# A change to a kernel

A Trainium2 kernel in Tile. Each change is traced through the code before it is run; then its result is given, and at the end why.

## The inputs

The reference program's inputs, by name, type and shape:

~~~text
x: float32 [16, 1024, 64]
adj: float32 [16, 1024, 1024]
nodemask: bool [16, 1024]
L0_gnn_W1: float32 [64, 128]
L0_gnn_b1: float32 [128]
L0_gnn_W2: float32 [128, 64]
L0_gnn_b2: float32 [64]
L2_gnn_W_qkv: float32 [1536, 64]
L2_gnn_W_proj: float32 [64, 512]
L2_gnn_b_proj: float32 [64]
L2_gnn_W_gamma: float32 [2, 64]
L2_gnn_b_gamma: float32 [2]
L3_gnn_weight: float32 [64, 64]
L3_gnn_bias: float32 [64]
~~~

## The kernel

This version passes the check below. Parts that the changes do not touch are left out, as marked.

~~~python
from contextlib import ExitStack
import concourse.bass as bass
import concourse.tile as tile
from concourse import mybir
from concourse._compat import with_exitstack
from concourse.masks import make_identity
F32 = mybir.dt.float32
BF = mybir.dt.bfloat16
HP = mybir.dt.float16
I32 = mybir.dt.int32
I16 = mybir.dt.int16
U8 = mybir.dt.uint8
AF = mybir.ActivationFunctionType
OP = mybir.AluOpType
AX = mybir.AxisListType
PSUM = bass.MemoryType.PSUM
DRAM = bass.MemoryType.DRAM
P = 128
# ... lines 19 to 21 left out
NQ = 6
NBK = 64
BKW = 16
# ... lines 25 to 28 left out
def tile_preln_adj_stack(
# ... lines 30 to 32 left out
    adj: bass.AP,
# ... lines 34 to 37 left out
    b2: bass.AP,
    WqkvT: bass.AP,
    WprojT: bass.AP,
# ... lines 41 to 46 left out
):
    nc = tc.nc
    B, N, D = x.shape
    C = N // P
    H = 8
    HD = W1.shape[1]
    NH = N // 512
    NG = D // 8
    SCALE = float(D) ** -0.5
# ... lines 56 to 71 stand in the diff
        return scrp.tile(list(shape), dt, name=name)
    scr_i = sc("scr_i", (P, 5, P), I32)
    scr_f = sc("scr_f", (P, 3, P))
    identf = const.tile([P, P], F32, name="identf")
    make_identity(nc, identf)
    ident = const.tile([P, P], BF, name="ident")
    nc.vector.tensor_copy(ident, identf)
    identh = const.tile([P, P], HP, name="identh")
    nc.vector.tensor_copy(identh, identf)
    rev_i = sc("rev_i", (P, N), I32)
    nc.gpsimd.iota(rev_i, pattern=[[1, N]], base=0, channel_multiplier=0)
    rev_a = sc("rev_a", (P, N), I32)
    rev_b = sc("rev_b", (P, N), I32)
    nc.vector.memset(rev_a, 0)
    for b_ in range(N.bit_length() - 1):
        up = N.bit_length() - 2 - 2 * b_
        nc.vector.tensor_scalar(
            rev_b, rev_i, 1 << b_, abs(up), op0=OP.bitwise_and,
# ... lines 90 to 97 stand in the diff
    nc.gpsimd.iota(fmp_i, pattern=[[1, P]], base=0, channel_multiplier=-1)
    fmp = scr_f[:, 0, :]
    nc.vector.tensor_copy(fmp, fmp_i)
    dif_k = const.tile([P, P], BF, name="dif_k")
    nc.vector.scalar_tensor_tensor(dif_k, fmp, 2.0, identf, op0=OP.is_equal, op1=OP.subtract)
    nc.vector.tensor_scalar(dif_k, dif_k, KHI, None, op0=OP.mult)
    nc.vector.memset(dif_k[:, 0:2], 0.0)
    less_h = const.tile([P, P], HP, name="less_h")
    nc.vector.tensor_scalar(less_h, identf, -LOW, None, op0=OP.mult)
# ... lines 107 to 111 left out
    sel_w = const.tile([P, 2, 2 * BKW], HP, name="sel_w")
    nc.vector.tensor_scalar(par_i, prow_i, 1, None, op0=OP.bitwise_and)
    par = const.tile([P, 2], F32, name="par")
    nc.vector.tensor_copy(par[:, 1:2], par_i[:, 0:1])
    nc.vector.tensor_scalar(par[:, 0:1], par[:, 1:2], -1.0, 1.0, op0=OP.mult, op1=OP.add)
    for c2 in range(2):
        cols = slice(c2 * BKW, (c2 + 1) * BKW)
        for i, w in enumerate((1.0, LOW)):
            nc.vector.tensor_scalar(
                sel_w[:, i, cols], fcol_i[:, :BKW], 0.0, w, op0=OP.mult, op1=OP.add
            )
            nc.vector.tensor_scalar(sel_w[:, i, cols], sel_w[:, i, cols], par[:, c2 : c2 + 1], None, op0=OP.mult)
    def bits_reversed(x, bits, n, name):
        r, u = sc(name + "_r", (P, n), I32), sc(name + "_u", (P, n), I32)
# ... lines 126 to 138 left out
    fpl = sc("fpl", (P, P), I32)
    nc.vector.tensor_scalar(fpl, fcol_i, 15, None, op0=OP.bitwise_and)
    fplr = bits_reversed(fpl, 4, P, "fpl")
    ppl = sc("ppl", (P, P), I32)
# ... lines 143 to 145 left out
    nc.vector.tensor_tensor(same, pblk, fblk, OP.is_equal)
    to30 = const.tile([P, 1], I32, name="to30")
    nc.vector.tensor_scalar(to30, pplr[:, 0:1], -1.0, 30.0, op0=OP.mult, op1=OP.add)
    tri = scr_f[:, 2, :]
    nc.vector.tensor_tensor(tri, pplr, fplr, OP.is_le)
    nc.vector.tensor_tensor(tri, tri, same, OP.mult)
    nc.vector.tensor_scalar(tri, tri, 0.5, None, op0=OP.mult)
    nth = const.tile([P, P], BF, name="nth")
    nc.vector.scalar_tensor_tensor(nth, identf, -32.0, tri, op0=OP.mult, op1=OP.add)
    less_k = const.tile([P, P], BF, name="less_k")
    nc.vector.tensor_scalar(less_k, identf, -1.0 / KHI, None, op0=OP.mult)
    sel_t = const.tile([P, 2, 32], F32, name="sel_t")
    nc.vector.memset(sel_t, 0.0)
    for i in range(2):
        nc.vector.tensor_tensor(sel_t[:, i, 8 * i : 8 * i + 8], pblk[:, 0:8], fcol_i[:, 0:8], OP.is_equal)
    sel_c = const.tile([P, 2 * (D - 8) + 8], F32, name="sel_c")
    nc.vector.memset(sel_c, 0.0)
    nc.vector.tensor_scalar(pblk, prow_i, 7, None, op0=OP.bitwise_and)
    nc.vector.tensor_tensor(sel_c[:, D - 8 : D], pblk[:, 0:8], fcol_i[:, 0:8], OP.is_equal)
    tab_d = const.tile([P, 2, P], F32, name="tab_d")
    fbk = sc("fbk", (P, P), I32)
    nc.vector.tensor_scalar(fbk, fcol_i, 1, None, op0=OP.logical_shift_right)
    pbk = sc("pbk", (P, P), I32)
    nc.vector.tensor_scalar(pbk, prow_i, 63, None, op0=OP.bitwise_and)
    pbkr = bits_reversed(pbk, 6, P, "pbk")
    for e in range(2):
        nc.vector.tensor_tensor(tab_d[:, e, :], fbk, pbkr, OP.is_equal)
    nc.vector.tensor_scalar(pbkr, pbkr, 1.0, None, op0=OP.add)
    fnx = sc("fnx", (P, P))
    nc.vector.tensor_tensor(fnx, fbk, pbkr, OP.is_equal)
    nc.vector.tensor_scalar(pbk, prow_i, 6, None, op0=OP.logical_shift_right)
    for e in range(2):
        nc.vector.tensor_tensor(tab_d[:, e, :], tab_d[:, e, :], fnx, OP.subtract)
# ... lines 179 to 184 stand in the diff
    nc.vector.tensor_copy(iota_b.rearrange("p b s -> p (b s)"), fbk)
    one_i = const.tile([P, 1], I32, name="one_i")
    nc.vector.memset(one_i, 1)
    mid_c = const.tile([P, 2], F32, name="mid_c")
    nc.vector.memset(mid_c[:, 0:1], MID)
    nc.vector.memset(mid_c[:, 1:2], MID * LOW)
    sel_q = const.tile([P, NQ, 2 * BKW], BF, name="sel_q")
    for q in range(NQ):
        nc.vector.tensor_scalar(
            sel_q[:, q, :], prow_i[:, : 2 * BKW], float(q), KHI, op0=OP.is_equal, op1=OP.mult
        )
    q_half = const.tile([P, 2], I32, name="q_half")
    nc.vector.tensor_scalar(q_half[:, 0:1], prow_i[:, 0:1], 1, None, op0=OP.logical_shift_right)
    nc.vector.tensor_scalar(q_half[:, 1:2], prow_i[:, 0:1], 1, None, op0=OP.bitwise_and)
    q_tau = const.tile([P, 1], F32, name="q_tau")
    nc.vector.tensor_scalar(q_tau, q_half[:, 0:1], 1.0, None, op0=OP.add)
    q_add = const.tile([P, 1], F32, name="q_add")
    nc.vector.tensor_scalar(q_add, q_half[:, 1:2], 3.0, None, op0=OP.mult)
    r_tau = const.tile([P, 1], F32, name="r_tau")
    w_one = const.tile([P, 1], F32, name="w_one")
    w_frac = const.tile([P, 1], F32, name="w_frac")
    rq_i = const.tile([P, 3], I32, name="rq_i")
    rq_f = const.tile([P, 3], F32, name="rq_f")
# ... lines 208 to 211 left out
    nc.vector.tensor_scalar(rq_f[:, 0:1], rq_i[:, 1:2], 4.0, rq_i[:, 0:1], op0=OP.mult, op1=OP.add)
# ... lines 213 to 215 left out
    for q in range(NQ):
        wt = TAUW[q // 2]
        for dst, val in (
            (r_tau, q // 2 + 1.0), (w_one, (1 - q % 2) * wt), (w_frac, (2 * (q % 2) - 1) * wt / 4)
        ):
            nc.vector.tensor_scalar(
                rq_f[:, 1:2], rq_f[:, 0:1], float(q), val, op0=OP.is_equal, op1=OP.mult
            )
            nc.vector.tensor_tensor(dst, dst, rq_f[:, 1:2], OP.add)
    at = const.tile([P, C, NBK + 1, 2], BF, name="at")
    nc.vector.memset(at, 0.0)
    w1 = const.tile([P, HD], F32, name="w1")
    for s in range(2):
        nc.sync.dma_start(w1[s * D : (s + 1) * D, :], W1)
    w2 = const.tile([HD, D], F32, name="w2")
# ... lines 231 to 240 stand in the diff
    nc.sync.dma_start(w3, W3)
    def row(src, n, name):
        t = const.tile([P, n], F32, name=name)
        nc.sync.dma_start(t, src.rearrange("(o n) -> o n", o=1).to_broadcast([P, n]))
        return t
    b2r = row(b2, D, "b2r")
    bpr = row(b_proj, D, "bpr")
    bgr = row(b_gamma, 2, "bgr")
# ... lines 249 to 259 stand in the diff
    def bc(ap, shape):
# ... lines 261 to 267 stand in the diff
        nc.vector.tensor_scalar(mean, mean, 1.0 / D, None, op0=OP.mult)
# ... lines 269 to 275 stand in the diff
        sd = small("sd", [P, C])
        act(sd, ve, AF.Sqrt)
        r = small("r", [P, C])
        nc.vector.reciprocal(r, sd)
        e = small("e", [P, C])
        nc.vector.tensor_tensor(e, r, r, OP.mult)
        nc.vector.tensor_tensor(e, e, ve, OP.mult)
# ... lines 283 to 322 stand in the diff
            nc.vector.tensor_scalar(
                do, m, float(T_THRESH), mask[:, b * C + c : b * C + c + 1], op0=OP.is_gt, op1=OP.mult
            )
            mi = small("mi", [P, 1], I32)
            nc.vector.tensor_scalar(mi, m, 1.0, None, op0=OP.add)
            nc.vector.tensor_scalar(mi, mi, 1, None, op0=OP.logical_shift_right)
# ... lines 329 to 349 stand in the diff
        steps = []
        for l in range(L):
            for k in range(l, -1, -1):
                steps.append((l, k))
        half = N // 2
        def sides(X, l, k):
            st = 1 << (L - 1 - k)
            v = X.rearrange("p (u two s) -> p u two s", two=2, s=st)
            lo, hi = v[:, :, 0, :], v[:, :, 1, :]
            return lo, (hi[:, ::-1, :] if k == l else hi), hi
        def like(X, k):
# ... lines 361 to 384 stand in the diff
        back = [fetch(i) for i in range(last, last - 3, -1)]
        for n in range(len(steps) - 1, -1, -1):
            l, k = steps[n]
            if n % 2 == 1 or n == len(steps) - 1:
# ... lines 389 to 430 stand in the diff
                )
            nc.vector.tensor_scalar(m1[:, t * 512 : (t + 1) * 512], pm, -1.0, None, op0=OP.add)
# ... lines 433 to 447 stand in the diff
        nc.vector.tensor_scalar(coef, nr, w_frac, w_one, op0=OP.mult, op1=OP.add)
# ... lines 449 to 462 stand in the diff
                    df[:, :, c2, :, e], pd[:, :, :, c2].rearrange("p q c -> p c q"),
                    par[:, c2 : c2 + 1], None, op0=OP.mult,
                )
        tab = sb.tile([P, 3, D // 2, 2 * BKW], BF, tag="tab", bufs=1, name="tab")
        df = df.rearrange("p c s q e -> p (c s q e)")
        for i in range(3):
            part = tab[:, i].rearrange("p c k -> p (c k)")
            nc.vector.tensor_copy(part, df)
            if i < 2:
                nc.vector.tensor_tensor(df, df, part, OP.subtract)
        return tab
    def pair_weights(c0, bk, pw):
# ... lines 475 to 495 stand in the diff
            nc.vector.tensor_scalar(c1[:, pp, :], c1[:, pp, :], -MID, None, op0=OP.add)
        late = None
        for pp in range(4):
# ... lines 499 to 513 stand in the diff
            act(c1[:, pp, :], pw_, AF.Identity, bias=mid_c[:, 0:1], scale=1.0 / LOW)
            late = (pp, pw_)
            yield None
        low_part(*late)
        yield None
    def picks(s, bk, pw, valid, tab, krow, kmod, coef, hT):
        weights = {}
        steps = [(g, t, q) for g in range(NG) for t in range(NH) for q in range(NQ)]
        tables = {}
        def make(g, t):
            gen = group(g, t, bk, pw, valid, weights)
            tables[g, t] = next(gen)
# ... lines 526 to 581 stand in the diff
            state[n] = [pz, vs]
# ... lines 583 to 608 stand in the diff
                nc.vector.tensor_tensor(hT[rows, hs], hT[rows, hs], acc[rows, :], OP.add)
        last = len(steps)
        for n in range(last + 2):
            if n < last:
                compare(n)
                if steps[n][2] == 0 and n + NQ < last:
                    coming = make(*steps[n + NQ][:2])
            if 0 <= n - 1 < last:
                bits(n - 1)
# ... lines 618 to 632 stand in the diff
                )
# ... lines 634 to 808 stand in the diff
]
_TRANSPOSED = ("L2_gnn_W_qkv", "L2_gnn_W_proj", "L2_gnn_W_gamma")
def kernel(**inputs):
# ... lines 812 to 814 left out
    from concourse import mybir as _mybir
    from concourse.bass_utils import run_bass_kernel_spmd as _run
    nc = _bacc.Bacc("TRN2", target_bir_lowering=False, num_devices=1)
    arrays, args = {}, []
    for name in _INS:
# ... lines 820 to 826 left out
        args.append(nc.dram_tensor(f"in_{name}_dram", a.shape, _mybir.dt.from_np(a.dtype), kind="ExternalInput").ap())
    shape = tuple(inputs["x"].shape)
    args.append(nc.dram_tensor("out_0_dram", shape, _mybir.dt.float32, kind="ExternalOutput").ap())
# ... lines 830 to 833 left out
~~~

## The check

Each version is built for the chip and then run in the instruction-level simulator with its race detector on. The run must end, and the outputs must be finite and agree with the reference within bounds. A version can fail by a data race, a semaphore race, a deadlock, NaN or inf, wrong values, a read of memory that it has not written, or a refusal by the build. The simulator fills memory that was never written with NaN and refuses most reads of bytes that still belong to an earlier tile. Tile gives a tile its slot at its first write; tiles of one tag take their slots in the order in which the code first writes them, while other ready work may be reordered; a deadlock over slots is found when the kernel is built.

## Change 1, to the kernel above

~~~diff
--- before.py
+++ after.py
@@ -56,16 +56,24 @@
     const = ctx.enter_context(tc.tile_pool(name="const", bufs=1))
     dram = ctx.enter_context(tc.tile_pool(name="dram", bufs=2, space=DRAM))
     ps = ctx.enter_context(tc.tile_pool(name="ps", bufs=1, space=PSUM))
-    def t4(name, shape=(P, N), dt=F32):
-        return sb.tile(list(shape), dt, tag="t4", bufs=8, name=name)
-    def t2(name, shape=(P, 512), dt=F32):
-        return sb.tile(list(shape), dt, tag="t2", bufs=6, name=name)
-    def small(name, shape, dt=F32, bufs=4):
+    def a4(name, shape=(P, N), dt=F32):
+        return sb.tile(list(shape), dt, tag="a4", bufs=5, name=name)
+    def tb(name, shape, dt):
+        return sb.tile(list(shape), dt, tag="tb", bufs=6, name=name)
+    def a2(name, shape=(P, 512), dt=F32):
+        return sb.tile(list(shape), dt, tag="a2", bufs=5, name=name)
+    def pa(name, shape=(P, 512), dt=F32):
+        return ps.tile(list(shape), dt, tag="pa", bufs=5, name=name)
+    def b4(name, shape=(P, N), dt=F32):
+        return sb.tile(list(shape), dt, tag="b4", bufs=2, name=name)
+    def b2_(name, shape=(P, 512), dt=F32):
+        return sb.tile(list(shape), dt, tag="b2", bufs=3, name=name)
+    def pb(name, shape=(P, 512), dt=F32):
+        return ps.tile(list(shape), dt, tag="pb", bufs=1, name=name)
+    def pb2(name, shape=(P, N), dt=F32):
+        return ps.tile(list(shape), dt, tag="pb2", bufs=1, name=name)
+    def small(name, shape, dt=F32, bufs=3):
         return sb.tile(list(shape), dt, tag="s_" + name, bufs=bufs, name=name)
-    def wk(name, shape=(P, 512), dt=F32):
-        return ps.tile(list(shape), dt, tag="wk", bufs=2, name=name)
-    def mm(name, shape=(P, 512), dt=F32):
-        return ps.tile(list(shape), dt, tag="mm", bufs=6, name=name)
     scr = ctx.enter_context(ExitStack())
     scrp = scr.enter_context(tc.tile_pool(name="scr", bufs=1))
     def sc(name, shape=(P, P), dt=F32):
@@ -90,8 +98,10 @@
             op1=OP.logical_shift_left if up >= 0 else OP.logical_shift_right,
         )
         nc.vector.tensor_tensor(rev_a, rev_a, rev_b, OP.bitwise_or)
-    rev = const.tile([P, N], HP, name="rev")
+    rev = sc("rev", (P, N), HP)
     nc.vector.tensor_copy(rev, rev_a)
+    rev_d = dram.tile([P, N], HP, name="rev_d")
+    nc.sync.dma_start(rev_d, rev)
     not_i = const.tile([P, P], BF, name="not_i")
     nc.vector.tensor_scalar(not_i, identf, -1.0, 1.0, op0=OP.mult, op1=OP.add)
     fmp_i = scr_i[:, 0, :]
@@ -179,6 +189,8 @@
         ph_ = sc("ph_", (P, P))
         nc.vector.tensor_scalar(ph_, pbk, float(e), None, op0=OP.is_equal)
         nc.vector.tensor_tensor(tab_d[:, e, :], tab_d[:, e, :], ph_, OP.mult)
+    ones_f = const.tile([P, 1], F32, name="ones_f")
+    nc.vector.memset(ones_f, 1.0)
     ones = const.tile([P, P], BF, name="ones")
     nc.vector.memset(ones, 1.0)
     iota_b = const.tile([P, NBK, 2], BF, name="iota_b")
@@ -231,10 +243,16 @@
     nc.sync.dma_start(w2, W2)
     b1c = const.tile([HD, 1], F32, name="b1c")
     nc.sync.dma_start(b1c, b1.rearrange("(h o) -> h o", o=1))
-    wqkv = const.tile([D, 3 * H * D], F32, name="wqkv")
-    nc.sync.dma_start(wqkv, WqkvT)
-    wproj = const.tile([P, 4, D], F32, name="wproj")
-    nc.sync.dma_start(wproj, WprojT.rearrange("(k p) o -> p k o", p=P))
+    wqkv = const.tile([P, 3 * H * D], F32, name="wqkv")
+    nc.sync.dma_start(wqkv[:D, :], WqkvT)
+    nc.sync.dma_start(wqkv[D:, : H * D], WqkvT[:, : H * D])
+    wproj = const.tile([P, 4, 2, D], F32, name="wproj")
+    nc.vector.memset(wproj, 0.0)
+    for e in range(2):
+        rows = slice(e * D, (e + 1) * D)
+        nc.sync.dma_start(
+            wproj[rows, :, e, :], WprojT.rearrange("(k p) o -> p k o", p=P)[rows]
+        )
     wg = const.tile([D, 2], F32, name="wg")
     nc.sync.dma_start(wg, WgT)
     w3 = const.tile([D, D], F32, name="w3")
@@ -249,11 +267,11 @@
     b3r = row(b3, D, "b3r")
     scr.close()
     sb = ctx.enter_context(tc.tile_pool(name="sb", bufs=1))
-    mk_u = t2("mk_u", (B * C, P), U8)
+    mk_u = a2("mk_u", (B * C, P), U8)
     nc.sync.dma_start(mk_u, nodemask.rearrange("b (c p) -> (b c) p", p=P))
-    mk_f = t2("mk_f", (B * C, P))
+    mk_f = a2("mk_f", (B * C, P))
     nc.vector.tensor_scalar(mk_f, mk_u, 0.0, None, op0=OP.not_equal)
-    mk_p = wk("mk_p", (P, B * C))
+    mk_p = pa("mk_p", (P, B * C))
     nc.tensor.transpose(mk_p, mk_f, identf[: B * C, : B * C])
     mask = const.tile([P, B * C], F32, name="mask")
     nc.vector.tensor_copy(mask, mk_p)
@@ -261,7 +279,7 @@
         return ap.to_broadcast(list(shape))
     def act(out_, in_, func=AF.Copy, **kw):
         nc.scalar.activation(out_, in_, func, **kw)
-    def norm_relu(xr, h):
+    def norm_relu(xr, h, t2):
         sh = [P, C, D]
         mean = small("mean", [P, C])
         nc.vector.tensor_reduce(mean, xr, AX.X, OP.add)
@@ -269,7 +287,7 @@
         d = t2("d", (P, C, D))
         nc.vector.tensor_tensor(d, xr, bc(mean[:, :, None], sh), OP.subtract)
         sq = t2("sq", (P, C, D))
-        nc.gpsimd.tensor_tensor(sq, d, d, OP.mult)
+        act(sq, d, AF.Square)
         ve = small("ve", [P, C])
         nc.vector.tensor_reduce(ve, sq, AX.X, OP.add)
         nc.vector.tensor_scalar(ve, ve, 1.0 / D, EPS, op0=OP.mult, op1=OP.add)
@@ -283,40 +301,33 @@
         nc.vector.tensor_scalar(e, e, -0.5, 1.5, op0=OP.mult, op1=OP.add)
         nc.vector.tensor_tensor(r, r, e, OP.mult)
         nc.vector.scalar_tensor_tensor(h, d, 0.0, bc(r[:, :, None], sh), op0=OP.max, op1=OP.mult)
-    def to_cols(h, name):
-        hT = sb.tile([D, N], F32, tag="hT", bufs=1, name=name)
+    def to_cols(h, hT, rows):
+        n = h.shape[2]
         for s in range(NH):
-            pt = mm("pt", (D, 4, P))
+            pt = pb("pt", (n, 4, P))
             for c in range(4):
                 nc.tensor.transpose(pt[:, c, :], h[:, 4 * s + c, :], identf)
-            nc.vector.tensor_copy(hT[:, s * 512 : (s + 1) * 512], pt.rearrange("d c p -> d (c p)"))
-        return hT
-    def adj_cols(ad, name):
-        aT = t4(name, (P, C, P))
-        for s in range(2):
-            pt = mm("pa")
-            pt = pt.rearrange("p (c i) -> p c i", c=4)
-            for c in range(4):
-                j = 4 * s + c
-                nc.tensor.transpose(pt[:, c, :], ad[:, j * P : (j + 1) * P], identf)
-            if s:
-                nc.vector.tensor_copy(aT[:, 4:8, :], pt)
-            else:
-                nc.scalar.copy(aT[:, 0:4, :], pt)
+            nc.scalar.copy(hT[rows, s * 512 : (s + 1) * 512], pt[rows].rearrange("d c p -> d (c p)"))
+    def chunk_cols(ad, name):
+        aT = sb.tile([P, C, P], F32, tag="bt", bufs=2, name=name)
+        pt = pb2("pcols", (P, C, P))
+        for j in range(C):
+            nc.tensor.transpose(pt[:, j, :], ad[:, j * P : (j + 1) * P], identf)
+        nc.scalar.copy(aT, pt)
         return aT
     def adj_rows(b, c):
-        ad = sb.tile([P, N], F32, tag="adj", bufs=4, name="ad")
+        ad = sb.tile([P, N], F32, tag="adj", bufs=3, name="ad")
         nc.sync.dma_start(ad, adj[b, c * P : (c + 1) * P, :])
         return ad
     def dilate(b):
-        keep = sb.tile([P, C, N], BF, tag="big", bufs=2, name="keep")
+        keeps = [tb("keep", (P, 2, N), BF) for _ in range(C // 2)]
         valid = sb.tile([P, C, N], BF, tag="valid", bufs=1, name="valid")
         for c in range(C):
             blk = slice(c * P, (c + 1) * P)
-            nb = t2("nb", (P, N), BF)
+            nb = sb.tile([P, N], BF, tag="cw", bufs=9, name="nb")
             nc.vector.tensor_scalar(nb, adj_rows(b, c), 0.0, None, op0=OP.is_gt)
             nc.vector.tensor_tensor(nb[:, blk], nb[:, blk], not_i, OP.mult)
-            cum = t4("cum")
+            cum = a4("cum")
             nc.vector.tensor_tensor_scan(cum, nb, nb, 0.0, OP.add, OP.max)
             m = cum[:, N - 1 : N]
             do = small("do", [P, 1])
@@ -329,21 +340,22 @@
             sk = small("sk", [P, 2])
             nc.vector.tensor_copy(sk[:, 0:1], mi)
             nc.vector.tensor_scalar(sk[:, 1:2], mi, 2.0, None, op0=OP.mult)
-            a = t2("a", (P, N), BF)
+            a = sb.tile([P, N], BF, tag="cw", bufs=9, name="a")
             nc.vector.tensor_scalar(a, cum, sk[:, 0:1], None, op0=OP.is_equal)
             nc.vector.scalar_tensor_tensor(a, cum, sk[:, 1:2], a, op0=OP.is_equal, op1=OP.add)
-            rem = t2("rem", (P, N), BF)
+            rem = sb.tile([P, N], BF, tag="cw", bufs=9, name="rem")
             nc.vector.scalar_tensor_tensor(rem, a, do, nb, op0=OP.mult, op1=OP.mult)
-            nc.vector.tensor_scalar(keep[:, c, :], rem, -1.0, 1.0, op0=OP.mult, op1=OP.add)
+            nc.vector.tensor_scalar(keeps[c // 2][:, c % 2, :], rem, -1.0, 1.0, op0=OP.mult, op1=OP.add)
             nc.vector.tensor_tensor(nb, nb, rem, OP.subtract)
             nc.vector.tensor_tensor(nb[:, blk], nb[:, blk], ident, OP.add)
-            pt = mm("pv", (P, C, P), BF)
+            pt = pa("pv", (P, C, P), BF)
             for j in range(C):
                 nc.tensor.transpose(pt[:, j, :], nb[:, j * P : (j + 1) * P], ident)
             nc.scalar.copy(valid[:, :, blk], pt)
+            yield 8.0
         for j in range(C):
-            nc.vector.tensor_tensor(valid[:, j, :], valid[:, j, :], keep[:, j, :], OP.mult)
-        return valid
+            nc.vector.tensor_tensor(valid[:, j, :], valid[:, j, :], keeps[j // 2][:, j % 2, :], OP.mult)
+        yield valid
     def ranks(V):
         L = N.bit_length() - 1
         F = V
@@ -361,24 +373,25 @@
             return X.rearrange("p (u s) -> p u s", s=1 << (L - 1 - k))
         md = dram.tile([(len(steps) + 1) // 2, P, 2, half], HP, name="md")
         for n, (l, k) in enumerate(steps):
-            G = sb.tile([P, N], F32, tag="t4", bufs=8, name="sv")
+            G = sb.tile([P, N], F32, tag="a4", bufs=5, name="sv")
             lo, hi, _ = sides(F, l, k)
             olo, _, ohi = sides(G, l, k)
             if n % 2 == 0:
-                m = sb.tile([P, 2, half], HP, tag="cw", bufs=10, name="sm")
+                m = sb.tile([P, 2, half], HP, tag="cw", bufs=9, name="sm")
             nc.vector.tensor_tensor(like(m[:, n % 2, :], k), lo, hi, OP.is_gt)
             nc.vector.tensor_tensor(olo, lo, hi, OP.min)
             nc.vector.tensor_tensor(ohi, lo, hi, OP.max)
             if n % 2 == 1 or n == len(steps) - 1:
                 nc.sync.dma_start(md[n // 2, :, : n % 2 + 1, :], m[:, : n % 2 + 1, :])
             F = G
-            yield None
+            yield 1.6
         vs = dram.tile([P, N], F32, name="vs_d")
         nc.sync.dma_start(vs, F)
-        R = rev
+        R = sb.tile([P, N], HP, tag="v", bufs=7, name="rev")
+        nc.sync.dma_start(R, rev_d)
         last = (len(steps) - 1) // 2
         def fetch(i):
-            m = sb.tile([P, 2, half], HP, tag="cw", bufs=10, name="sb")
+            m = sb.tile([P, 2, half], HP, tag="cw", bufs=9, name="sb")
             w = min(2, len(steps) - 2 * i)
             nc.sync.dma_start(m[:, :w, :], md[i, :, :w, :])
             return m
@@ -389,42 +402,42 @@
                 m = back.pop(0)
                 if n // 2 >= 3:
                     back.append(fetch(n // 2 - 3))
-            G = sb.tile([P, N], HP, tag="ob", bufs=5, name="sr")
+            G = sb.tile([P, N], HP, tag="v", bufs=7, name="sr")
             lo, _, hi = sides(R, l, k)
             olo, ohi, _ = sides(G, l, k)
-            d = sb.tile([P, half], HP, tag="d1", bufs=4, name="sd")
+            d = sb.tile([P, half], HP, tag="d1", bufs=2, name="sd")
             nc.vector.tensor_tensor(like(d, k), hi, lo, OP.subtract)
             nc.vector.tensor_tensor(d, d, m[:, n % 2, :], OP.mult)
             nc.vector.tensor_tensor(olo, lo, like(d, k), OP.add)
             nc.vector.tensor_tensor(ohi, hi, like(d, k), OP.subtract)
             R = G
-            yield None
-        pt = mm("pr", (P, C, P), HP)
+            yield 1.6
+        pt = pa("pr", (P, C, P), HP)
         for j in range(C):
             nc.tensor.transpose(pt[:, j, :], R[:, j * P : (j + 1) * P], identh)
-        rs = t2("rs", (P, C, P), HP)
+        rs = a2("rs", (P, C, P), HP)
         nc.scalar.copy(rs, pt)
         rk = dram.tile([P, C, P], HP, name="rk_d")
         nc.sync.dma_start(rk, rs)
         yield rk, vs
     def places(rk):
-        ri = t2("ri", (P, C, D), I32)
+        ri = a2("ri", (P, C, D), I32)
         nc.vector.tensor_copy(ri, rk)
-        bi = t2("bi", (P, C, D), I32)
+        bi = a2("bi", (P, C, D), I32)
         nc.vector.tensor_scalar(bi, ri, 4, None, op0=OP.logical_shift_right)
         bk = sb.tile([P, C, D], BF, tag="bk", bufs=1, name="bk")
         nc.vector.tensor_copy(bk, bi)
-        ti = t2("ti", (P, C, D), I32)
+        ti = a2("ti", (P, C, D), I32)
         nc.vector.tensor_scalar(ti, ri, 15, None, op0=OP.bitwise_and)
-        tj = t2("tj", (P, C, D), I32)
+        tj = a2("tj", (P, C, D), I32)
         nc.vector.tensor_tensor(tj, bc(one_i[:, :, None], [P, C, D]), ti, OP.logical_shift_left)
         pw = sb.tile([P, C, D], BF, tag="pw", bufs=1, name="pw")
         nc.vector.tensor_copy(pw, tj)
         return bk, pw
     def positions(valid):
-        m1 = t4("m1", dt=I16)
+        m1 = a4("m1", dt=I16)
         for t in range(NH):
-            pm = wk("pm")
+            pm = pa("pm")
             for j in range(C):
                 nc.tensor.matmul(
                     pm, ones, valid[:, j, t * 512 : (t + 1) * 512], start=j == 0, stop=j == C - 1
@@ -433,15 +446,15 @@
         krow = sb.tile([P, NQ, N], I16, tag="krow", bufs=1, name="krow")
         for ti in range(3):
             for up in range(2):
-                n = t4("n", dt=I16)
+                n = a4("n", dt=I16)
                 nc.vector.tensor_scalar(n, m1, ti + 1.0, 3.0 * up, op0=OP.mult, op1=OP.add)
                 nc.vector.tensor_scalar(krow[:, 2 * ti + up, :], n, 2, None, op0=OP.logical_shift_right)
-        n6 = t4("n6", dt=I16)
+        n6 = a4("n6", dt=I16)
         nc.vector.tensor_scalar(n6, m1, q_tau, q_add, op0=OP.mult, op1=OP.add)
         nc.vector.tensor_scalar(n6, n6, 2, 15, op0=OP.logical_shift_right, op1=OP.bitwise_and)
         kmod = sb.tile([P, N], BF, tag="kmod", bufs=1, name="kmod")
         nc.vector.tensor_copy(kmod, n6)
-        nr = t4("nr", dt=I16)
+        nr = a4("nr", dt=I16)
         nc.vector.tensor_scalar(nr, m1, r_tau, None, op0=OP.mult)
         nc.vector.tensor_scalar(nr, nr, 3, None, op0=OP.bitwise_and)
         coef = sb.tile([P, N], BF, tag="coef", bufs=1, name="coef")
@@ -449,14 +462,14 @@
         return krow, kmod, coef
     def sorted_table(s, vs):
         rows = slice(s * D, (s + 1) * D)
-        u = t4("u", (P, 8, D))
-        pt = mm("put", (P, 8, D))
+        u = a4("u", (P, 8, D))
+        pt = pa("put", (P, 8, D))
         for q in range(8):
             nc.tensor.transpose(pt[:, q, :], vs[rows, q * P : (q + 1) * P], identf[rows, rows])
         nc.scalar.copy(u, pt)
-        df = t4("df", (P, D // 2, 2, 8, 2))
+        df = a4("df", (P, D // 2, 2, 8, 2))
         for e in range(2):
-            pd = mm("pd", (P, 8, D // 2, 2))
+            pd = pa("pd", (P, 8, D // 2, 2))
             nc.tensor.matmul(pd, tab_d[:, e, :], u, start=True, stop=True)
             for c2 in range(2):
                 nc.vector.tensor_scalar(
@@ -475,21 +488,20 @@
         sh = [P, C, NBK, 2]
         ib = bc(iota_b[:, None, :, :], sh)
         b_ = bc(bk[:, :, None, c0 : c0 + 2], sh)
-        cw = sb.tile(sh, BF, tag="cw", bufs=10, name="cw")
+        cw = sb.tile(sh, BF, tag="cw", bufs=9, name="cw")
         nc.vector.tensor_tensor(cw, ib, b_, OP.is_gt)
-        eq = t2("eq", sh, BF)
+        eq = a2("eq", sh, BF)
         nc.vector.tensor_tensor(eq, ib, b_, OP.is_equal)
         nc.vector.tensor_tensor(at[:, :, 1:, :], eq, bc(pw[:, :, None, c0 : c0 + 2], sh), OP.mult)
-        dw = sb.tile(sh, BF, tag="cw", bufs=10, name="dw")
+        dw = sb.tile(sh, BF, tag="cw", bufs=9, name="dw")
         nc.vector.tensor_tensor(dw, at[:, :, 1:, :], at[:, :, :NBK, :], OP.subtract)
         return cw, dw
     def group(g, t, bk, pw, valid, weights):
         hs = slice(t * 512, (t + 1) * 512)
-        tb = sb.tile([P, 3, 4, 512], I16, tag="big", bufs=2, name="tb")
-        yield tb
-        cum = tb[:, 0]
-        c1 = tb[:, 1].bitcast(HP)
-        c0 = tb[:, 2].bitcast(HP)
+        cum = tb("cum", (P, 4, 512), I16)
+        c1 = tb("c1", (P, 4, 512), HP)
+        c0 = tb("c0", (P, 4, 512), HP)
+        yield cum, c1, c0
         def low_part(pp, pw_):
             nc.tensor.matmul(pw_, less_h, c1[:, pp, :], start=False, stop=True, skip_group_check=True)
             act(c0[:, pp, :], pw_, AF.Identity, bias=mid_c[:, 1:2])
@@ -499,15 +511,15 @@
             if t == 0:
                 weights[pp] = pair_weights(8 * g + 2 * pp, bk, pw)
             cw, dw = (w.rearrange("p c b s -> p c (b s)") for w in weights[pp])
-            pc = wk("pc")
+            pc = pa("pc")
             for j in range(C):
                 nc.tensor.matmul(pc, cw[:, j, :], valid[:, j, hs], start=j == 0, stop=j == C - 1)
             nc.scalar.copy(cum[:, pp, :], pc)
-            cm = sb.tile([P, 512], I16, tag="d1", bufs=4, name="cm")
+            cm = sb.tile([P, 512], I16, tag="d1", bufs=2, name="cm")
             nc.vector.tensor_scalar(cm, cum[:, pp, :], 15, 0x4300, op0=OP.bitwise_and, op1=OP.bitwise_or)
             if late is not None:
                 low_part(*late)
-            pw_ = wk("pword")
+            pw_ = pa("pword")
             for j in range(C):
                 nc.tensor.matmul(pw_, dw[:, j, :], valid[:, j, hs], start=j == 0, stop=False, skip_group_check=True)
             nc.tensor.matmul(pw_, dif_k, cm.bitcast(BF), start=False, stop=False, skip_group_check=True)
@@ -526,56 +538,56 @@
             return gen
         coming = make(0, 0)
         for _ in coming:
-            pass
+            yield 4.0
         coming = iter(())
         state = {}
         vs_of = {}
         def compare(n):
             g, t, q = steps[n]
             hs = slice(t * 512, (t + 1) * 512)
-            tb = tables[g, t]
-            le = sb.tile([P, 4, 512], HP, tag="t4", bufs=8, name="le")
+            cum, c1, c0 = tables[g, t]
+            le = a4("le", (P, 4, 512), HP)
             nc.vector.tensor_tensor(
-                le, tb[:, 0], bc(krow[:, q : q + 1, hs], [P, 4, 512]), OP.is_le
+                le, cum, bc(krow[:, q : q + 1, hs], [P, 4, 512]), OP.is_le
             )
-            pa = sb.tile([P, 4, 512], HP, tag="t4", bufs=8, name="pa")
-            nc.vector.tensor_tensor(pa, le, tb[:, 2].bitcast(HP), OP.mult)
-            pb = sb.tile([P, 4, 512], HP, tag="t4", bufs=8, name="pb")
-            nc.vector.tensor_tensor(pb, le, tb[:, 1].bitcast(HP), OP.mult)
-            val = mm("val")
+            wa = a4("wa", (P, 4, 512), HP)
+            nc.vector.tensor_tensor(wa, le, c0, OP.mult)
+            wb = a4("wb", (P, 4, 512), HP)
+            nc.vector.tensor_tensor(wb, le, c1, OP.mult)
+            val = pa("val")
             for i in range(3):
                 for pp in range(4):
                     nc.tensor.matmul(
                         val[32 * pp : 32 * pp + 32, :], tab[:, i, 4 * g + pp, :], le[:, pp, :],
                         start=i == 0, stop=i == 2, tile_position=(0, 32 * pp),
                     )
-            vs = t2("vs")
+            vs = a2("vs")
             nc.scalar.copy(vs, val)
-            prep = mm("prep")
+            prep = pa("prep")
             for i in range(3):
                 for pp in range(4):
                     w, r = (
-                        (sel_q[:, q, :], kmod[:, hs]), (sel_w[:, 0, :], pa[:, pp, :]),
-                        (sel_w[:, 1, :], pb[:, pp, :]),
+                        (sel_q[:, q, :], kmod[:, hs]), (sel_w[:, 0, :], wa[:, pp, :]),
+                        (sel_w[:, 1, :], wb[:, pp, :]),
                     )[i]
                     nc.tensor.matmul(
                         prep[32 * pp : 32 * pp + 32, :], w, r, start=i == 0, stop=i == 2,
                         tile_position=(0, 32 * pp),
                     )
-            wi = t2("wi", dt=I32)
+            wi = a2("wi", dt=I32)
             nc.scalar.copy(wi, prep)
             state[n] = [wi, vs]
         def bits(n):
             wi, vs = state[n]
-            bit = t2("bit", dt=I32)
+            bit = a2("bit", dt=I32)
             nc.vector.tensor_scalar(
                 bit, wi, to30, 0x40000000, op0=OP.logical_shift_left, op1=OP.bitwise_and
             )
-            kap = t2("kap", dt=I32)
+            kap = a2("kap", dt=I32)
             nc.vector.tensor_scalar(
                 kap, wi, 0xF0000, 0x4B000000, op0=OP.bitwise_and, op1=OP.bitwise_or
             )
-            pz = mm("pz")
+            pz = pa("pz")
             up = lambda x: x.bitcast(BF).rearrange("p (n two) -> p n two", two=2)[:, :, 1]
             nc.tensor.matmul(pz, nth, up(bit), start=True, stop=False)
             nc.tensor.matmul(pz, less_k, up(kap), start=False, stop=True)
@@ -583,26 +595,24 @@
         def value(n):
             g, t, q = steps[n]
             pz, vs = state.pop(n)
-            v = sb.tile([P, 512], F32, tag="ob", bufs=5, name="v")
+            v = sb.tile([P, 512], F32, tag="v", bufs=7, name="v")
             nc.vector.scalar_tensor_tensor(v, pz, -191.0, vs, op0=OP.is_equal, op1=OP.mult)
             vs_of[q] = v
-            if q == 3:
-                vs_of["sum"] = mm("agg")
-            if q == 3 or q == NQ - 1:
-                agg = vs_of["sum"]
-                for i in range(4 if q == 3 else 2):
-                    h = q // 4
+            if q == NQ - 1:
+                agg = pa("agg")
+                for q_ in range(NQ):
+                    h, i = divmod(q_, 4)
                     nc.tensor.matmul(
-                        agg[32 * i : 32 * i + 32, :], sel_t[:, h, :], vs_of.pop(4 * h + i),
+                        agg[32 * i : 32 * i + 32, :], sel_t[:, h, :], vs_of.pop(q_),
                         start=h == 0, stop=h == 1 or i > 1, tile_position=(0, 32 * i),
                         skip_group_check=True,
                     )
             if q == NQ - 1:
                 hs = slice(t * 512, (t + 1) * 512)
-                w = t2("w")
+                w = a2("w")
                 nc.vector.tensor_tensor(w, agg, coef[:, hs], OP.mult)
                 rows = slice(s * D, (s + 1) * D)
-                acc = mm("acc")
+                acc = pa("acc")
                 nc.tensor.matmul(
                     acc[rows, :], sel_c[:, D - 8 - 8 * g : 2 * D - 8 - 8 * g], w, start=True, stop=True
                 )
@@ -618,15 +628,16 @@
             next(coming, None)
             if 0 <= n - 2:
                 value(n - 2)
+            yield 6.0
     def ranked(b):
-        h = sb.tile([P, C, 2, D], F32, tag="t4", bufs=8, name="h0")
+        h = a4("h0", (P, C, 2, D))
         for s in range(2):
-            xr = t2("x0", (P, C, D))
+            xr = a2("x0", (P, C, D))
             nc.sync.dma_start(xr, x[b + s].rearrange("(c p) d -> p c d", p=P))
-            norm_relu(xr, h[:, :, s, :])
-        V = t4("sv0")
+            norm_relu(xr, h[:, :, s, :], a2)
+        V = a4("sv0")
         for s in range(NH):
-            pt = mm("pt0", (P, 4, P))
+            pt = pa("pt0", (P, 4, P))
             for c in range(4):
                 nc.tensor.transpose(
                     pt[:, c, :], h[:, 4 * s + c].rearrange("p s d -> p (s d)"), identf
@@ -634,175 +645,202 @@
             nc.scalar.copy(V[:, s * 512 : (s + 1) * 512], pt.rearrange("d c p -> d (c p)"))
         hd = dram.tile([P, N], F32, name="h_d")
         nc.sync.dma_start(hd, V)
-        yield None
+        yield 10.0
         for r in ranks(V):
-            if r is None:
-                yield None
+            if isinstance(r, float):
+                yield r
         yield (hd,) + r
-    def layer0(b, xr, h_d, rk_d, vs_d):
+    def layer0(b, h_d, rk_d, vs_d):
         s = b % 2
         rows = slice(s * D, (s + 1) * D)
+        for valid in dilate(b):
+            if isinstance(valid, float):
+                yield valid
         hT = sb.tile([P, N], F32, tag="hT", bufs=1, name="h0T")
         nc.sync.dma_start(hT[rows, :], h_d[rows, :])
-        rk = t2("rk", (P, C, D), HP)
+        rk = a2("rk", (P, C, D), HP)
         nc.sync.dma_start(rk, rk_d[:, :, rows])
-        vs = t4("vs")
+        vs = a4("vs")
         nc.sync.dma_start(vs[rows, :], vs_d[rows, :])
         bk, pw = places(rk)
-        valid = dilate(b)
         tab = sorted_table(s, vs)
-        picks(s, bk, pw, valid, tab, *positions(valid), hT)
-        y = mm("y0", (P, C, D))
+        yield 10.0
+        where = positions(valid)
+        yield 10.0
+        yield from picks(s, bk, pw, valid, tab, *where, hT)
+        xr = sb.tile([P, C, D], F32, tag="xr", bufs=2, name="xr")
+        nc.sync.dma_start(xr, x[b].rearrange("(c p) d -> p c d", p=P))
+        y = pa("y0", (P, C, D))
         for t in range(NH):
-            ph = wk("ph", (HD, 512))
+            ph = pa("ph", (HD, 512))
             nc.tensor.matmul(ph, w1[rows, :], hT[rows, t * 512 : (t + 1) * 512], start=True, stop=True)
-            hid = t2("hid", (HD, 512))
+            hid = a2("hid", (HD, 512))
             act(hid, ph, AF.Relu, bias=b1c)
             for c in range(4):
                 nc.tensor.matmul(
                     y[:, 4 * t + c, :], hid[:, c * P : (c + 1) * P], w2, start=True, stop=True
                 )
-        o = t2("o0", (P, C, D))
+        o = a2("o0", (P, C, D))
         nc.vector.tensor_tensor(o, y, bc(b2r[:, None, :], [P, C, D]), OP.add)
         nc.vector.tensor_tensor(o, o, bc(mask[:, b * C : (b + 1) * C, None], [P, C, D]), OP.mult)
         nc.vector.tensor_tensor(xr, xr, o, OP.add)
+        yield xr
     def layer1(b, xr):
-        h = sb.tile([P, C, D + 1], F32, tag="h", bufs=2, name="h1")
-        nc.gpsimd.memset(h[:, :, D : D + 1], 1.0)
-        norm_relu(xr, h[:, :, :D])
+        h = b2_("h1", (P, C, D))
+        norm_relu(xr, h, b2_)
+        yield 0.5
         for i in range(C):
-            aT = adj_cols(adj_rows(b, i), "aT1")
-            po = wk("po1", (P, D + 1))
+            aT = chunk_cols(adj_rows(b, i), "aT1")
+            po = pb("po1", (P, 2, D))
             for j in range(C):
-                nc.tensor.matmul(po, aT[:, j, :], h[:, j, :], start=j == 0, stop=j == C - 1)
-            o = small("o1", [P, D + 1], bufs=2)
-            nc.vector.tensor_tensor(o, po, h[:, i, :], OP.add)
+                nc.tensor.matmul(po[:, 0, :], aT[:, j, :], h[:, j, :], start=j == 0, stop=j == C - 1, skip_group_check=True)
+            for j in range(C):
+                nc.tensor.matmul(po[:, 1, 0:1], aT[:, j, :], ones_f, start=j == 0, stop=j == C - 1, skip_group_check=True)
+            o = small("o1", [P, D], bufs=2)
+            nc.vector.tensor_tensor(o, po[:, 0, :], h[:, i, :], OP.add)
             rc = small("rc1", [P, 1], bufs=2)
-            nc.vector.reciprocal(rc, o[:, D : D + 1])
-            nc.vector.tensor_scalar(o[:, :D], o[:, :D], rc, None, op0=OP.mult)
+            nc.vector.tensor_scalar(rc, po[:, 1, 0:1], 1.0, None, op0=OP.add)
+            nc.vector.reciprocal(rc, rc)
+            nc.vector.tensor_scalar(o, o, rc, None, op0=OP.mult)
             ok = small("ok1", [P, D], I32, bufs=2)
-            nc.vector.tensor_tensor(ok, o[:, :D], o[:, :D], OP.is_equal)
+            nc.vector.tensor_tensor(ok, o, o, OP.is_equal)
             z = small("z1", [P, D], bufs=2)
             nc.gpsimd.memset(z, 0.0)
-            nc.vector.copy_predicated(z, ok, o[:, :D])
+            nc.vector.copy_predicated(z, ok, o)
             nc.vector.tensor_tensor(xr[:, i, :], xr[:, i, :], z, OP.add)
-    def layer2(b, xr, meanwhile, res):
-        h = sb.tile([P, C, D], F32, tag="h", bufs=2, name="h2")
-        norm_relu(xr, h)
-        hT = to_cols(h, "h2T")
-        pg = wk("pg", (P, C, 2))
+            yield 0.3
+    def layer2(b, xr):
+        h = b4("h2", (P, C, 2, D))
+        norm_relu(xr, h[:, :, 0, :], b2_)
+        hT = sb.tile([P, N], F32, tag="hT2", bufs=1, name="h2T")
+        to_cols(h[:, :, 0, :], hT, slice(0, D))
+        pg = pb("pg", (P, C, 2))
         for j in range(C):
-            nc.tensor.matmul(pg[:, j, :], hT[:, j * P : (j + 1) * P], wg, start=True, stop=True)
+            nc.tensor.matmul(pg[:, j, :], hT[:D, j * P : (j + 1) * P], wg, start=True, stop=True)
         gm = small("gm", [P, C, 2])
         nc.vector.tensor_tensor(gm, pg, bc(bgr[:, None, :], [P, C, 2]), OP.add)
         act(gm, gm, AF.Exp)
         g0 = small("g0", [P, C])
         nc.vector.tensor_scalar(g0, gm[:, :, 0], SCALE, None, op0=OP.mult)
-        hq = t2("hq", (P, C, D))
-        nc.vector.tensor_tensor(hq, h, bc(g0[:, :, None], [P, C, D]), OP.mult)
-        hqT = to_cols(hq, "hqT")
+        nc.vector.tensor_tensor(h[:, :, 1, :], h[:, :, 0, :], bc(g0[:, :, None], [P, C, D]), OP.mult)
+        to_cols(h.rearrange("p c s d -> p c (s d)"), hT, slice(D, P))
+        nc.vector.tensor_tensor(xr, xr, bc(bpr[:, None, :], [P, C, D]), OP.add)
+        yield 0.7
         HW = H * D
-        kT = sb.tile([P, H // 2, N], F32, tag="big", bufs=2, name="kT")
         for pr in range(H // 2):
-            for t in range(NH):
-                pk = wk("pk")
-                nc.tensor.matmul(
-                    pk, wqkv[:, HW + pr * P : HW + (pr + 1) * P], hT[:, t * 512 : (t + 1) * 512],
-                    start=True, stop=True,
-                )
-                nc.vector.tensor_copy(kT[:, pr, t * 512 : (t + 1) * 512], pk)
-        v = sb.tile([P, C, HW], F32, tag="big", bufs=2, name="v2")
-        for j in range(C):
-            pv = wk("pv2")
-            nc.tensor.matmul(pv, hT[:, j * P : (j + 1) * P], wqkv[:, 2 * HW :], start=True, stop=True)
-            nc.scalar.copy(v[:, j, :], pv)
-        for i in range(C):
-            ad = adj_rows(b, i)
-            pq = wk("pq", (P, H // 2, P))
-            for pr in range(H // 2):
-                nc.tensor.matmul(
-                    pq[:, pr, :], wqkv[:, pr * P : (pr + 1) * P], hqT[:, i * P : (i + 1) * P],
-                    start=True, stop=True,
-                )
-            qT = t2("qT", (P, H // 2, P))
-            nc.scalar.copy(qT, pq)
-            ao = mm("ao", (P, H, D))
-            sums = small("sums", [P, H])
-            for hh in range(H):
-                pr, lo = hh // 2, (hh % 2) * D
-                s = t4("s")
+            kT = sb.tile([P, N], F32, tag="kT", bufs=1, name="kT")
+            qT = sb.tile([P, N], F32, tag="qT", bufs=1, name="qT")
+            v = sb.tile([P, C, P], F32, tag="v2", bufs=1, name="v2")
+            for dst, rows, c0 in ((kT, slice(0, D), HW), (qT, slice(D, P), 0)):
                 for t in range(NH):
                     hs = slice(t * 512, (t + 1) * 512)
-                    sc = wk("sc")
+                    pk = pb("pk")
                     nc.tensor.matmul(
-                        sc, qT[lo : lo + D, pr, :], kT[lo : lo + D, pr, hs], start=True, stop=True
+                        pk, wqkv[rows, c0 + pr * P : c0 + (pr + 1) * P], hT[rows, hs],
+                        start=True, stop=True,
                     )
+                    nc.scalar.copy(dst[:, hs], pk)
+            for t in range(NH):
+                pv = pb("pv2", (P, 4, P))
+                for c in range(4):
+                    j = 4 * t + c
+                    nc.tensor.matmul(
+                        pv[:, c, :], hT[:D, j * P : (j + 1) * P],
+                        wqkv[:D, 2 * HW + pr * P : 2 * HW + (pr + 1) * P], start=True, stop=True,
+                    )
+                nc.scalar.copy(v[:, 4 * t : 4 * t + 4, :], pv)
+            yield 0.5
+            for i in range(C):
+                ad = adj_rows(b, i)
+                act(ad, ad, AF.Copy, scale=gm[:, i, 1:2])
+                sums = small("sums", [P, 2])
+                eTs = []
+                for e in range(2):
+                    lo = e * D
+                    sp = pb2("sp")
+                    for t in range(NH):
+                        hs = slice(t * 512, (t + 1) * 512)
+                        nc.tensor.matmul(
+                            sp[:, hs], qT[lo : lo + D, i * P : (i + 1) * P], kT[lo : lo + D, hs],
+                            start=True, stop=True,
+                        )
+                    s = b4("s")
+                    nm = small("nm", [P, 1])
+                    nc.vector.tensor_tensor_reduce(
+                        s, sp, ad, -1.0, 3.0e38, op0=OP.add, op1=OP.min, accum_out=nm
+                    )
+                    act(s, s, AF.Exp, bias=nm, scale=-1.0, accum_out=sums[:, e : e + 1])
+                    eTs.append(chunk_cols(s, "eT"))
+                ao = pb("ao", (P, P))
+                for j in range(C):
+                    for e in range(2):
+                        lo = e * D
+                        nc.tensor.matmul(
+                            ao[lo : lo + D, :], v[:, j, lo : lo + D], eTs[e][:, j, :],
+                            start=j == 0, stop=j == C - 1, tile_position=(0, lo), skip_group_check=True,
+                        )
+                rs = small("rs", [P, 2])
+                nc.vector.reciprocal(rs, sums)
+                aT = small("aoT", [P, P], bufs=2)
+                nc.scalar.copy(aT, ao)
+                pp = pb("pp", (P, 2, D))
+                nc.tensor.matmul(pp, aT, wproj[:, pr], start=True, stop=True)
+                for e in range(2):
                     nc.vector.scalar_tensor_tensor(
-                        s[:, hs], ad[:, hs], gm[:, i, 1:2], sc, op0=OP.mult, op1=OP.add
+                        xr[:, i, :], pp[:, e, :], rs[:, e : e + 1], xr[:, i, :], op0=OP.mult, op1=OP.add
                     )
-                nm = small("nm", [P, 1])
-                nc.vector.tensor_reduce(nm, s, AX.X, OP.max, negate=True)
-                act(s, s, AF.Exp, bias=nm, accum_out=sums[:, hh : hh + 1])
-                eT = adj_cols(s, "eT")
-                for j in range(C):
-                    nc.tensor.matmul(
-                        ao[:, hh, :], eT[:, j, :], v[:, j, hh * D : (hh + 1) * D],
-                        start=j == 0, stop=j == C - 1,
-                    )
-                for _ in range(2):
-                    res = next(meanwhile, res)
-            rs = small("rs", [P, H])
-            nc.vector.reciprocal(rs, sums)
-            an = t2("an", (P, H, D))
-            nc.vector.tensor_tensor(an, ao, bc(rs[:, :, None], [P, H, D]), OP.mult)
-            pa = mm("pan", (P, 4, P))
-            af = an.rearrange("p h d -> p (h d)")
-            for k in range(4):
-                nc.tensor.transpose(pa[:, k, :], af[:, k * P : (k + 1) * P], identf)
-            aT = t2("anT", (P, 4, P))
-            nc.scalar.copy(aT, pa)
-            pp = wk("pp", (P, D))
-            for k in range(4):
-                nc.tensor.matmul(pp, aT[:, k, :], wproj[:, k, :], start=k == 0, stop=k == 3)
-            o = small("o2", [P, D], bufs=2)
-            nc.vector.tensor_tensor(o, pp, bpr, OP.add)
-            nc.vector.tensor_tensor(xr[:, i, :], xr[:, i, :], o, OP.add)
-        return res
+                yield 1.0
     def layer3(b, xr):
-        h = sb.tile([P, C, D], F32, tag="h", bufs=2, name="h3")
-        norm_relu(xr, h)
-        hT = to_cols(h, "h3T")
-        ph = wk("ph3", (P, C, D))
+        h = b2_("h3", (P, C, D))
+        norm_relu(xr, h, b2_)
+        hT = sb.tile([P, N], F32, tag="hT2", bufs=1, name="h3T")
+        to_cols(h, hT, slice(0, D))
+        ph = pb("ph3", (P, C, D))
         for j in range(C):
-            nc.tensor.matmul(ph[:, j, :], hT[:, j * P : (j + 1) * P], w3, start=True, stop=True)
-        hid = sb.tile([P, C, D], F32, tag="h", bufs=2, name="hid3")
-        nc.vector.tensor_copy(hid, ph)
+            nc.tensor.matmul(ph[:, j, :], hT[:D, j * P : (j + 1) * P], w3, start=True, stop=True)
+        hid = b2_("hid3", (P, C, D))
+        nc.scalar.copy(hid, ph)
+        nc.vector.tensor_tensor(xr, xr, bc(b3r[:, None, :], [P, C, D]), OP.add)
+        yield 0.5
         for i in range(C):
-            aT = adj_cols(adj_rows(b, i), "aT3")
-            po = wk("po3", (P, D))
+            aT = chunk_cols(adj_rows(b, i), "aT3")
+            po = pb("po3", (P, D))
             for j in range(C):
                 nc.tensor.matmul(po, aT[:, j, :], hid[:, j, :], start=j == 0, stop=j == C - 1)
-            o = small("o3", [P, D], bufs=2)
-            nc.vector.tensor_tensor(o, po, b3r, OP.add)
-            nc.vector.tensor_tensor(xr[:, i, :], xr[:, i, :], o, OP.add)
+            nc.vector.tensor_tensor(xr[:, i, :], xr[:, i, :], po, OP.add)
+            yield 0.3
         nc.sync.dma_start(out[b].rearrange("(c p) d -> p c d", p=P), xr)
-    def load_x(b):
-        xr = sb.tile([P, C, D], F32, tag="xr", bufs=2, name="xr")
-        nc.sync.dma_start(xr, x[b].rearrange("(c p) d -> p c d", p=P))
-        return xr
-    for ready in ranked(0):
-        pass
-    xr = load_x(0)
-    for b in range(B):
+    done, pairs = {}, {}
+    def first(b):
         if b % 2 == 0:
-            now, ready = ready, None
-        layer0(b, xr, *now)
-        layer1(b, xr)
-        nxt = load_x(b + 1) if b + 1 < B else None
-        ahead = b % 2 == 0 and b + 2 < B
-        ready = layer2(b, xr, ranked(b + 2) if ahead else iter(()), ready)
-        layer3(b, xr)
-        xr = nxt
+            for r in ranked(b):
+                if isinstance(r, float):
+                    yield r
+            pairs[b // 2] = r
+        for r in layer0(b, *pairs[b // 2]):
+            if isinstance(r, float):
+                yield r
+        done[b] = r
+    def rest(b):
+        xr = done.pop(b)
+        yield from layer1(b, xr)
+        yield from layer2(b, xr)
+        yield from layer3(b, xr)
+    def together(one, one_all, two, two_all):
+        at_, whole = [0.0, 0.0], (one_all, two_all)
+        live = [one, two]
+        while live[0] is not None or live[1] is not None:
+            i = 0 if live[1] is None or (live[0] is not None and at_[0] <= at_[1]) else 1
+            r = next(live[i], None)
+            if r is None:
+                live[i] = None
+            else:
+                at_[i] += r / whole[i]
+    for b in range(B + 1):
+        together(
+            first(b) if b < B else iter(()), 880.0 if b % 2 == 0 else 700.0,
+            rest(b - 1) if b else iter(()), 41.0,
+        )
 _INS = [
     "x", "adj", "nodemask", "L0_gnn_W1", "L0_gnn_b1", "L0_gnn_W2", "L0_gnn_b2", "L2_gnn_W_qkv",
     "L2_gnn_W_proj", "L2_gnn_b_proj", "L2_gnn_W_gamma", "L2_gnn_b_gamma", "L3_gnn_weight", "L3_gnn_bias",
~~~

### Trace

1. The hunks in order.
 - Pools: `t4/t2/wk/mm` become `a4` (5), `tb` (6), `a2` (5), `b4` (2), `b2` (3) in SBUF, and `pa` (5), `pb` (1), `pb2` (1) in PSUM; `small` drops to 3.
 - `rev` moves to scratch plus DRAM `rev_d`; `ones_f` is new; `wqkv` gets 128 rows; `wproj` becomes `[P,4,2,D]`.
 - `norm_relu` takes an allocator, and its square goes to ACT. `to_cols` takes a target and rows; `chunk_cols` uses `pb2`.
 - `dilate`, `ranks`, `picks`, `ranked` and `layer0` become float-yielding generators; `keep` is four `tb` tiles; `cw` 10 to 9, `d1` 4 to 2, `v` 7, `adj` 3.
 - `group` uses three tiles; `agg` is done whole at q=5.
 - `layer1` takes row sums by `ones_f`; `layer2` works by head pair; `layer3` folds in its bias; `together` interleaves `first(b)` with `rest(b-1)`.

2. PSUM. `pa` is 5 tiles of 2 KiB, `pb` one, and `pb2` `(P, N)` F32 is 4 KiB, two banks. 5+1+2 = 8 banks, exactly full. Each 512-column half of `sp` and each 128-column piece of `pcols` stays within one bank.

3. SBUF, in bytes per partition, N=1024, D=64, C=8. The `sb` pool:
 - a4 20480, tb 24576, a2 10240, b4 8192, b2 6144, adj 12288: 81920.
 - valid 16384, cw 18432, v 14336, d1 2048, bk+pw 2048: 135168.
 - krow 12288, kmod+coef 4096, tab 6144, xr 4096, hT 4096, hT2 4096: 169984.
 - bt 8192, kT, qT, v2 12288: 190464.
 - Smalls padded to 32 bytes: norm 480, dilate 288, gm 192, g0/sums/nm/rs 384, rc1 64, o1/ok1/z1 1536, aoT 1024: 3968.
 - Printed `const`, with HD=128 and only 128 bytes taken for the 512-byte mask: about 17792 (wqkv 6144, at 2080, wproj 2048, tab_d 1024 the largest).
 The sum is 212224 against about 208 KiB. It fits with about 768 bytes. The Trainium skill's SBUF page gives the usable size only as about 208 KiB, and a few constant lines are left out, so this stays a narrow margin. Scratch is closed before `sb` opens.

4. Names. Do new helpers collide with locals? `compare` formerly assigned `pa` and `pb`; these are now `wa`, `wb`. `group` no longer assigns `tb`, so `tb("cum", ...)` finds the helper. The argument `b2` and helper `b2_` differ, as do `at` and `at_`. Closed.

5. Is `a2` with five slots enough in `picks`? First-write order in iteration m is vs_m, wi_m, bit, kap, perhaps eq, perhaps w. After wi_m the live tiles are vs_{m-2}, vs_{m-1}, vs_m, wi_{m-1}, wi_m: five. `bit` needs a sixth, and vs_{m-2} is freed only by `value(m - 2)`, later in the code. That instruction needs pz_{m-2} (made last trip) and a `v` slot, not `bit`, so it is ready and may go ahead. Then `bit` fits and `kap` waits. `nc.tensor.matmul(pz, nth, up(bit), start=True, stop=False)` does not need `kap` and frees `bit`. So `kap` runs, and wi_{m-1} and kap go. The next trip starts with vs_{m-1}, vs_m, wi_m, so two more fit. At q=5, `w` comes after kap and eq with room. No cycle.

6. The `v` tag: six values are held until `if q == NQ - 1`, and seven slots exist, so the next q=0 value has a slot that frees vs. `agg`: divmod gives q 0..3 h=0 in quadrants 0..3 with start, then q 4 and 5 add into quadrants 0 and 1. The PSUM page limits a start's clearing to the quadrants written, so these chains do not disturb each other.

7. `pa` in `picks`: at most pz_{m-2}, pz_{m-1}, the late pword, pc and the new pword are held. The late pword is finished by `low_part(*late)` before the new one, and val and prep are freed by ACT copies. Five serve.

8. `tb`: four `keep` tiles die at the last multiply of `dilate`. Groups hold 3+3. The third group's cum is first written by `next(coming)` at n=6, after `compare(5)`, the first group's last reader. A group has five yields after its tables, so six calls finish it. `cw`: eight weights live over t=0 and t=1, all read before the next g begins; nine suffice.

9. Interleaving. `first` uses `a*`, `tb`, `pa`; `rest` uses `b*`, `pb`, `pb2`. Shared are `adj`, `xr` and the norm smalls. `adj` tiles live inside one unyielded stretch. `xr` is first written at the end of `layer0(b)` while `rest(b-1)` may hold the other: two. `first` keeps the last non-float r, the tuple or xr, so `done[b]` is right at the next round.

10. `rev_d` is written before `scr.close()`; `R` gets its DMA before `sides(R, ...)`. Tile tracks both.

11. `layer1`: `po[:, 0, :]` is finished before the group at `po[:, 1, 0:1]` starts. That start clears bits, not data. The divisor is row sum + 1, as the former ones column plus h's 1 gave.

12. `layer2` inputs. `to_cols(..., slice(0, D))` fills rows 0..63; the second call transposes 128 columns and copies rows 64..127, where the scaled half landed. q reads `wqkv[D:, pr*P...]`, columns 0..511, which the third DMA wrote; k and v read rows 0..63. Lhs and rhs start on the same partition each time.

13. Could row tiles 0 and 64 meet in one bank? `pk` for q reuses the only `pb` slot after the ACT copy of the previous one; `sp` of e=1 waits for `pcols` of e=0 to be copied. No.

14. Softmax: `tensor_tensor_reduce(s, sp, ad, -1.0, 3.0e38, op0=OP.add, op1=OP.min, accum_out=nm)`. Taken as scale then initial value, s = -(sp+ad) and nm = -max, so `act(..., bias=nm, scale=-1.0)` gives exp(score - max). It has one PSUM input, which is legal on VectorE. The builder's argument order is not printed, but only this reading fits the next line.

15. `ao`: partitions 0..63 and 64..127 hold two interleaved chains. The Trainium skill's PSUM page says different column tiles may use one bank together and bits are cleared per quadrant, so they are independent. `aT` rows are (e,d); `wproj[:, pr]` is zeroed first and holds each head's rows in its own e column, so `pp[:, e, :]` is one head's share, scaled by `rs`. The bias went into xr after the norm read it. `ao` is copied out before `pp` takes the slot.

16. `b4`: h2 dies before the s tiles; two serve. `b2` in `layer3`: d, sq, h, then hid3 after d and sq die. Closed.

17. Weighing: no certain fault is found. The riskiest access is `bit` in the five-slot `a2`, closed by the ready `value(m - 2)`. What remains is the thin SBUF margin and the reduce's argument order. The forecast is a pass.

Verdict before the run: it passes the check (chance of passing: 73 in 100).

### Result

The version passed the check. It also gave the right result on a Trainium2 chip.

## Why change 1 passed

A near version was refused by the build:

~~~text
ValueError: Not enough space for pool "sb" with 191.3125 kb per partition, max_allocated=0 in MemoryType.SB. There was 191.09375 kb per partition left
  Pool allocated at kernel.py:264
  line 866, in kernel: tile_preln_adj_stack(tc, *args)
~~~

From that version to this one:

~~~diff
--- before.py
+++ after.py
@@ -73,5 +73,5 @@
     def pb2(name, shape=(P, N), dt=F32):
         return ps.tile(list(shape), dt, tag="pb2", bufs=1, name=name)
-    def small(name, shape, dt=F32, bufs=4):
+    def small(name, shape, dt=F32, bufs=3):
         return sb.tile(list(shape), dt, tag="s_" + name, bufs=bufs, name=name)
     scr = ctx.enter_context(ExitStack())
@@ -247,6 +247,11 @@
     nc.sync.dma_start(wqkv[:D, :], WqkvT)
     nc.sync.dma_start(wqkv[D:, : H * D], WqkvT[:, : H * D])
-    wproj = const.tile([P, 4, D], F32, name="wproj")
-    nc.sync.dma_start(wproj, WprojT.rearrange("(k p) o -> p k o", p=P))
+    wproj = const.tile([P, 4, 2, D], F32, name="wproj")
+    nc.vector.memset(wproj, 0.0)
+    for e in range(2):
+        rows = slice(e * D, (e + 1) * D)
+        nc.sync.dma_start(
+            wproj[rows, :, e, :], WprojT.rearrange("(k p) o -> p k o", p=P)[rows]
+        )
     wg = const.tile([D, 2], F32, name="wg")
     nc.sync.dma_start(wg, WgT)
@@ -401,5 +406,5 @@
             lo, _, hi = sides(R, l, k)
             olo, ohi, _ = sides(G, l, k)
-            d = sb.tile([P, half], HP, tag="d1", bufs=3, name="sd")
+            d = sb.tile([P, half], HP, tag="d1", bufs=2, name="sd")
             nc.vector.tensor_tensor(like(d, k), hi, lo, OP.subtract)
             nc.vector.tensor_tensor(d, d, m[:, n % 2, :], OP.mult)
@@ -511,5 +516,5 @@
                 nc.tensor.matmul(pc, cw[:, j, :], valid[:, j, hs], start=j == 0, stop=j == C - 1)
             nc.scalar.copy(cum[:, pp, :], pc)
-            cm = sb.tile([P, 512], I16, tag="d1", bufs=3, name="cm")
+            cm = sb.tile([P, 512], I16, tag="d1", bufs=2, name="cm")
             nc.vector.tensor_scalar(cm, cum[:, pp, :], 15, 0x4300, op0=OP.bitwise_and, op1=OP.bitwise_or)
             if late is not None:
@@ -780,7 +785,5 @@
                 nc.scalar.copy(aT, ao)
                 pp = pb("pp", (P, 2, D))
-                for e in range(2):
-                    rows = slice(e * D, (e + 1) * D)
-                    nc.tensor.matmul(pp[:, e, :], aT[rows, :], wproj[rows, pr, :], start=True, stop=True)
+                nc.tensor.matmul(pp, aT, wproj[:, pr], start=True, stop=True)
                 for e in range(2):
                     nc.vector.scalar_tensor_tensor(
~~~

The version holds by a small SBUF margin, and `bufs=3` on `small` with `bufs=2` on `d1` keeps it. The rule is the message's: a pool must fit in what is left of each partition.

The near version's `sb` needed 191.3125 kb, 195904 bytes, with 191.09375 kb, 195680 bytes, left. It was over by 224 bytes.

- `small(..., bufs=3)` drops one slot of each default tag: `mean`, `ve`, `sd`, `r`, `e`, `do`, `mi`, `sk`, `g0`, `sums`, `nm`, `rs` at 32 bytes and `gm` at 64, so 448 bytes.
- `tag="d1", bufs=2` drops one 1024-byte tile.
- `wproj` as `[P, 4, 2, D]` costs `const` 1024 bytes more, so 194656 bytes are left.

The pool now needs 195904 - 1472 = 194432 bytes, and 224 remain. The `d1` cut alone would only have paid for `wproj`, leaving the same 224-byte overrun; that combination was not run.

The lower counts cause no deadlock. In code order each `d1` tile has its last reader before the next `d1` tile is first written, and the version built. The near version was refused before any program existed, so nothing else about it was run.

The trace in hindsight. The forecast was right. Step 3 decided it: its pool sum, 190464 + 3968 = 194432 bytes, equals the message's need less 1472. Its margin is false: "about 768 bytes" should be 224, since 194656 bytes were left after `wproj` grew. The difference of 544 bytes lies in what the step itself marked as uncertain: the left-out constants, the assumed `HD` and mask sizes, or the limit taken as 208 KiB. Step 12 has a slip: it says that the third DMA wrote `wqkv[D:, : H * D]`, but `wqkv` has only two DMAs and the second one writes it; its conclusion stands. Step 14 guessed the argument order of `tensor_tensor_reduce`; the right values support its reading. The pass also settles the slot doubts of steps 5, 7 and 8 as far as the build goes.

To carry over. When a change retags pools and enlarges a constant, add up both pools in bytes, including the padded small tiles times their `bufs`; here 224 bytes decided between refusal and a build.
